# A change to a kernel

A Trainium2 kernel in raw Bass. Each change is traced through the code before it is run; then its result is given, and at the end why.

## The inputs

From the reference program:

~~~python
kernel_name = 'mk_adj_ffn_d1_adj_r2_8a59fe'
~~~

The reference program's inputs, by name, type and shape:

~~~text
x: float32 [8, 2048, 128]
adj: float32 [2048, 2048]
L0_gnn_W: float32 [128, 128]
L0_ffn_router_w: float32 [8, 128]
L0_ffn_w1: float32 [8, 128, 128]
L0_ffn_b1: float32 [8, 128]
L0_ffn_w2: float32 [8, 128, 128]
L0_ffn_b2: float32 [8, 128]
~~~

## The kernel

This version passes the check below. Parts that the changes do not touch are left out, as marked.

~~~python
import concourse.bass as bass
from concourse import mybir
from contextlib import ExitStack
FP32 = mybir.dt.float32
FP32R = mybir.dt.float32r
ALU = mybir.AluOpType
ACT = mybir.ActivationFunctionType
AX = mybir.AxisListType
P = 128
class Plan:
    pass
def wait(eng, semaphore, n):
    if not isinstance(n, int) or n > 0:
        eng.wait_ge(semaphore, n)
def block(m, k):
    return 16 * k + m if k < 8 else 16 * m + k - 120
def gnn_moe_kernel(nc, x, adj, gnn_w, router_w, w1, b1, w2, b2, out):
    B, N, D = x.shape
    E = router_w.shape[0]
    MB = N // P
    CW = 512
    Q = CW // P
    U = 2 * MB
    v = Plan()
    v.x, v.adj, v.gnn_w, v.router_w, v.w1, v.b1, v.w2, v.b2, v.out = x, adj, gnn_w, router_w, w1, b1, w2, b2, out
    v.B, v.N, v.D, v.E, v.MB, v.CW, v.Q, v.U = B, N, D, E, MB, CW, Q, U
    v.EPS = 1e-5
    assert D == P and MB == 16 and B == 2 * Q and E == 8
    v.s_dram = nc.dram_tensor("s_scratch", (MB, P, 2, MB, P), FP32, kind="Internal").ap()
    v.z_dram = nc.dram_tensor("z_scratch", (U, P, 2, CW), FP32, kind="Internal").ap()
    v.c_dram = nc.dram_tensor("c_scratch", (U, 3 * E, CW), FP32, kind="Internal").ap()
    v.res_dram = nc.dram_tensor("res_scratch", (U, P, CW), FP32, kind="Internal").ap()
    v.x_units = x.rearrange("(h q) (n p) f -> h n p q f", q=Q, p=P)
    v.out_units = out.rearrange("(h q) (n p) f -> h n p q f", q=Q, p=P)
    ctx = ExitStack()
    with ctx:
        limit = nc.sbuf_usable_end
        cursor = [nc.sbuf_base]
        def sb(name, shape, dt, at=None):
            c = cursor if at is None else at
            size = 4
            for n in shape[1:]:
                size *= n
            c[0] = (c[0] + 63) // 64 * 64
            t = nc.alloc_sbuf_tensor_at(name, shape, dt, offset=c[0])
            c[0] += size
            return t
        def sem(name):
            return ctx.enter_context(nc.semaphore(name))
        v.banks = [ctx.enter_context(nc.psum_tensor(f"bank{i}", [P, 512], FP32)) for i in range(8)]
        v.ident = sb("ident", [P, P], FP32)
        v.one_col = sb("one_col", [P, 1], FP32)
        v.neg_half = sb("neg_half", [P, MB], FP32)
        v.rev_iota = sb("rev_iota", [P, MB, E], FP32)
        v.gnn_w_sb = sb("gnn_w_sb", [P, P], FP32)
        v.mean_of = sb("mean_of", [P, P], FP32)
        v.rwt_sb = sb("rwt_sb", [P, E], FP32)
        v.b1_sb = sb("b1_sb", [P, E], FP32)
        v.d_inv = sb("d_inv", [P, MB], FP32)
        v.d_out = sb("d_out", [P, MB], FP32)
        v.deg_neg = sb("deg_neg", [P, MB], FP32)
        cursor[0] = (cursor[0] + 63) // 64 * 64
        tri_at = cursor[0]
        v.s_tri = sb("s_tri", [P, 136, P], FP32)
        v.y1 = [sb(f"y1_{m}", [P, 2, CW], FP32R, [tri_at + (128 - 8 * m) * P * 4]) for m in range(MB)]
        v.y1_whole = [sb(f"y1_whole{m}", [P, CW], FP32, [tri_at + (128 - 8 * m + 4) * P * 4]) for m in range(MB)]
        y0_at = cursor[0]
        v.y0_hi = sb("y0_hi", [P, MB, CW], FP32R)
        lo_at = cursor[0]
        v.y0_lo = sb("y0_lo", [P, MB, CW], FP32R)
        v.hw0 = sb("hw0", [P, MB, CW], FP32, [lo_at])
        stage_at = [0, 0]
        v.stage = [None, None]
        for i in range(2):
            stage_at[i] = cursor[0]
            v.stage[i] = sb(f"stage{i}", [P, 2, MB, P], FP32R)
        misc = cursor[0]
        v.low, v.up = [None] * 3, [None] * 3
        ends = [0, 0, 0]
        for i, start in enumerate((y0_at, misc, stage_at[1])):
            at = [start]
            v.low[i] = sb(f"low{i}", [P, N], FP32, at)
            v.up[i] = sb(f"up{i}", [P, MB - 1, P], FP32, at)
            ends[i] = at[0]
        assert ends[0] <= y0_at + (MB // 2) * CW * 4 and ends[2] <= stage_at[1] + 2 * N * 4
        setup_at = [ends[1]]
# ... lines 87 to 92 stand in the diff
        at = [setup_at[0]]
        v.x_raw = [sb(f"x_raw{i}", [P, Q, P], FP32, at) for i in range(2)]
        early = [stage_at[0]]
        v.x_raw += [sb(f"x_raw{i}", [P, Q, P], FP32, early) for i in (2, 3)]
        v.x_t = [sb(f"x_t{i}", [P, CW], FP32, at) for i in range(2)]
        v.x_stats = sb("x_stats", [P, Q, 6], FP32, at)
        v.x_mv = sb("x_mv", [P, Q, 3], FP32, at)
        v.x_var = sb("x_var", [P, U, Q], FP32, at)
        v.x_rstd = sb("x_rstd", [P, U, Q], FP32, at)
        v.y_scale = sb("y_scale", [P, MB, Q], FP32, at)
        assert at[0] <= limit, at
        late = at[0]
        at = [misc]
        v.x_res = sb("x_res", [P, Q, P], FP32, at)
        v.x1 = sb("x1", [P, Q, P], FP32, at)
        v.z = sb("z", [P, Q, P], FP32, at)
        v.res = sb("res", [P, Q, P], FP32, at)
        v.z_t = sb("z_t", [P, CW], FP32, at)
        v.z_hl = sb("z_hl", [P, 2, CW], FP32R, at)
        v.stats = sb("stats", [P, Q, 6], FP32, at)
        v.mv = sb("mv", [P, Q, 2], FP32, at)
        v.var_eps = sb("var_eps", [P, Q], FP32, at)
        v.rstd = sb("rstd", [P, Q], FP32, at)
        T = v.T = 4 * Q
        v.logits = sb("logits", [P, T, E], FP32, at)
        assert at[0] <= setup_at[0], at
        at = [at[0]]
        v.same = sb("same", [P, T, E], FP32, at)
        v.key = sb("key", [P, T, E], FP32, at)
        v.is_1st = sb("is_1st", [P, T, E], FP32, at)
        v.others = sb("others", [P, T, E], FP32, at)
        v.is_2nd = sb("is_2nd", [P, T, E], FP32, at)
        v.shifted = sb("shifted", [P, T, E], FP32, at)
        v.expo = sb("expo", [P, T, E], FP32, at)
        v.picked = sb("picked", [P, T, E], FP32, at)
        v.top = sb("top", [P, T], FP32, at)
        v.top_key = sb("top_key", [P, T], FP32, at)
        v.sum_all = sb("sum_all", [P, T], FP32, at)
        v.sum_top = sb("sum_top", [P, T], FP32, at)
        v.guarded = sb("guarded", [P, T], FP32, at)
        v.inv_top = sb("inv_top", [P, T], FP32, at)
        v.gate_parts = sb("gate_parts", [P, T, 32], FP32, at)
        assert at[0] <= setup_at[0], (at, setup_at)
        at = [late]
        v.gate_x = sb("gate_x", [P, T, 32], FP32, at)
        assert at[0] <= limit, (at, limit)
        at = [y0_at]
        v.w1_hi = sb("w1_hi", [P, E, P], FP32R, at)
        v.w1_lo = sb("w1_lo", [P, E, P], FP32R, at)
        v.w2_hi = sb("w2_hi", [P, E, P], FP32R, at)
        v.w2_lo = sb("w2_lo", [P, E, P], FP32R, at)
        v.w_raw = sb("w_raw", [P, 2, E, P], FP32, at)
        v.b2_raw = sb("b2_raw", [2 * E, P], FP32, at)
        v.b2_lo = sb("b2_lo", [E, P], FP32R, at)
        v.b2_parts = sb("b2_parts", [P, P], FP32R, at)
        v.z_e = [sb(f"z_e{i}", [P, 2, CW], FP32R, at) for i in range(2)]
        v.c_parts = [sb(f"c_parts{i}", [P, CW], FP32R, at) for i in range(2)]
        v.r_e = [sb(f"r_e{i}", [P, CW], FP32, at) for i in range(2)]
        v.o_t = sb("o_t", [P, CW], FP32, at)
        v.fin = [sb(f"fin{i}", [P, CW], FP32, at) for i in range(2)]
        v.c_all = [sb("c_all0", [P, E, CW], FP32, at), sb("c_all1", [P, E, CW], FP32, [stage_at[1]])]
        assert at[0] <= stage_at[0], at
        R = v.R = 4
        at = [tri_at]
        v.act_h = [sb(f"act_h{i}", [P, CW], FP32, at) for i in range(R)]
        v.gated = [sb(f"gated{i}", [P, CW], FP32, at) for i in range(R)]
        v.g_hi = [sb(f"g_hi{i}", [P, CW], FP32R, at) for i in range(R)]
        v.g_lo = [sb(f"g_lo{i}", [P, CW], FP32R, at) for i in range(R)]
        assert at[0] <= y0_at, at
        setup, graph, experts = setup_stage(nc, sem, v), graph_stage(nc, sem, v), expert_stage(nc, sem, v)
        with nc.Block() as block_:
            @block_.sync
            def _(sp):
                setup.sync(sp)
                graph.sync(sp)
                experts.sync(sp)
            @block_.gpsimd
            def _(pool):
                setup.gpsimd(pool)
                graph.gpsimd(pool)
# ... lines 173 to 188 left out
def project_program(nc, sem, v):
    Q, CW, MB = v.Q, v.CW, v.MB
    ps_x, ps_p = v.banks[4], [v.banks[5] if k % 2 or k >= v.MB else v.banks[3] for k in range(v.U)]
    pr = Plan()
# ... lines 193 to 195 left out
    pr.x_mv_done = x_mv_done = sem("x_mv_done")
# ... lines 197 to 199 left out
    pr.xt_turned = xt_turned = sem("xt_turned")
    pr.xt_copied = xt_copied = sem("xt_copied")
    hw_done = sem("hw_done")
    pr.hw_kept = hw_kept = sem("hw_kept")
# ... lines 204 to 207 left out
    pr.y1_lo_done = y1_lo_done = sem("y1_lo_done")
# ... lines 209 to 226 left out
    def statistics(dve, k):
# ... lines 228 to 232 left out
        for q in range(Q):
            last = dve.bn_aggr(out=v.x_mv[:, q, 0:2], in_=v.x_stats[:, q, :])
        last.then_inc(x_mv_done, 1)
        dve.wait_ge(x_mv_done, k + 1)
        dve.tensor_reduce(out=v.x_var[:, k, :], in_=v.x_mv[:, :, 1:3], axis=AX.X, op=ALU.add).then_inc(x_var_done, 1)
# ... lines 238 to 259 left out
    def turn_x(pe, k):
        pe.wait_ge(x_in[slot(k)], loads_until(k))
        wait(pe, xt_copied, k)
        for q in range(Q):
            last = pe.transpose(ps_x[:, q * P:(q + 1) * P], v.x_raw[slot(k)][:, q, :], v.ident[:, :])
        last.then_inc(xt_turned, 1)
    def copy_x(act, k):
        act.wait_ge(xt_turned, k + 1)
        wait(act, hw_done, k - 1)
        act.activation(v.x_t[k % 2][:, :], ps_x[:, :], ACT.Copy).then_inc(xt_copied, 1)
    def project(pe, k):
        pe.wait_ge(xt_copied, k + 1)
# ... lines 272 to 279 left out
        for q in range(Q):
            last = pe.matmul(ps_p[k][:, q * P:(q + 1) * P], v.x_t[k % 2][:, q * P:(q + 1) * P], v.gnn_w_sb[:, :],
                             start=True, stop=True)
        last.then_inc(hw_done, 1)
    def keep(act, k):
# ... lines 285 to 288 left out
        else:
            act.wait_ge(x_rstd_done, k + 1)
            for q in range(Q):
                last = act.activation(v.hw0[:, m, q * P:(q + 1) * P], ps_p[k][:, q * P:(q + 1) * P], ACT.Identity,
                                      scale=v.x_rstd[:, k, q:q + 1])
            last.then_inc(hw_kept, 1)
# ... lines 295 to 312 left out
        dve.tensor_tensor(out=v.y1[m][:, 1, :], in0=v.y1_whole[m][:, :],
                          in1=v.y1[m][:, 0, :].bitcast(FP32), op=ALU.subtract).then_inc(y1_lo_done, 1)
    pr.load, pr.average_w, pr.centre_w, pr.statistics, pr.invert = load, average_w, centre_w, statistics, invert
    pr.scale_kept, pr.scale_by_d, pr.turn_x, pr.copy_x, pr.project = scale_kept, scale_by_d, turn_x, copy_x, project
    pr.keep, pr.scale, pr.high, pr.low, pr.wait_scaled = keep, scale, high, low, wait_scaled
    return pr
def stage_program(nc, sem, v):
    MB, Q = v.MB, v.Q
    ps_t = [v.banks[2], v.banks[3]]
    st = Plan()
    diag_done = sem("diag_done")
    st.s_turned = s_turned = sem("s_turned")
    st.hi_made = hi_made = sem("hi_made")
    st.lo_made = lo_made = sem("lo_made")
    st.acc_done = sem("acc_done")
    st.stage_out = [sem(f"stage_out{i}") for i in range(2)]
    def column(u):
        return MB - 1 - u
    def n_groups(u):
        return (column(u) + Q - 1) // Q
    st.groups_before = [sum(n_groups(i) for i in range(u)) for u in range(MB + 1)]
    st.ops_before = [u + st.groups_before[u] for u in range(MB + 1)]
    ops_with = [st.ops_before[u] + 2 + g for u in range(MB) for g in range(n_groups(u))]
    def direct(u):
        n = column(u)
        if n < 8:
            return v.s_tri[:, 17 * n:16 * n + 16, :]
        return v.s_tri[:, 17 * n - 120:16 * 15 + n - 120 + 1:16, :]
    def diagonal(dve, u):
        n = column(u)
        dve.wait_ge(v.deg_step, v.deg_steps_until(n))
        b = block(n, n)
        dve.scalar_tensor_tensor(out=v.s_tri[:, b, :], in0=v.ident[:, :], scalar=v.deg_neg[:, n:n + 1],
                                 in1=v.s_tri[:, b, :], op0=ALU.mult, op1=ALU.add).then_inc(diag_done, 1)
    def high_direct(act, u):
        n = column(u)
        act.wait_ge(diag_done, u + 1)
        if u == 1:
            act.wait_ge(v.summed, v.all_groups)
        wait(act, st.acc_done, u - 1)
        wait(act, st.stage_out[u % 2], 16 * (u // 2))
        act.activation(v.stage[u % 2][:, 0, n:MB, :], direct(u), ACT.Copy).then_inc(hi_made, 1)
    def low_direct(dve, u):
        n = column(u)
        dve.wait_ge(hi_made, st.ops_before[u] + 1)
        dve.tensor_tensor(out=v.stage[u % 2][:, 1, n:MB, :], in0=direct(u),
                          in1=v.stage[u % 2][:, 0, n:MB, :].bitcast(FP32), op=ALU.subtract).then_inc(lo_made, 1)
    def turn_group(pe, u, g):
        n, G = column(u), st.groups_before[u] + g
        if G >= 2:
            pe.wait_ge(lo_made, ops_with[G - 2])
        for m in range(Q * g, min(Q * g + Q, n)):
            i = m - Q * g
            last = pe.transpose(ps_t[G % 2][:, i * P:(i + 1) * P], v.s_tri[:, block(n, m), :], v.ident[:, :])
        last.then_inc(s_turned, 1)
    def high_group(act, u, g):
        n, G = column(u), st.groups_before[u] + g
        a, b = Q * g, min(Q * g + Q, n)
        act.wait_ge(s_turned, G + 1)
        act.activation(v.stage[u % 2][:, 0, a:b, :].rearrange("p m f -> p (m f)"), ps_t[G % 2][:, 0:(b - a) * P],
                       ACT.Copy).then_inc(hi_made, 1)
    def low_group(dve, u, g):
        n, G = column(u), st.groups_before[u] + g
        a, b = Q * g, min(Q * g + Q, n)
        dve.wait_ge(hi_made, ops_with[G])
        dve.tensor_tensor(out=v.stage[u % 2][:, 1, a:b, :].rearrange("p m f -> p (m f)"),
                          in0=ps_t[G % 2][:, 0:(b - a) * P],
                          in1=v.stage[u % 2][:, 0, a:b, :].rearrange("p m f -> p (m f)").bitcast(FP32),
                          op=ALU.subtract).then_inc(lo_made, 1)
    st.n_groups, st.diagonal, st.high_direct, st.low_direct = n_groups, diagonal, high_direct, low_direct
    st.turn_group, st.high_group, st.low_group = turn_group, high_group, low_group
    return st
def setup_stage(nc, sem, v):
    E, MB, CW, Q, N = v.E, v.MB, v.CW, v.Q, v.N
    low, up, s_tri, ident = v.low, v.up, v.s_tri, v.ident
    low_in = [sem(f"low_in{i}") for i in range(9)]
    up_in = [sem(f"up_in{i}") for i in range(9)]
    consts_made = sem("consts_made")
    turned = sem("turned")
    summed = v.summed = sem("summed")
# ... lines 393 to 398 stand in the diff
    d_out_made = v.d_out_made = sem("d_out_made")
    y_hi_done = sem("y_hi_done")
    y_lo_done = v.y_lo_done = sem("y_lo_done")
    small_in = v.small_in = sem("small_in")
    v.small_loads = 3
    ROWS = list(range(MB - 1, -1, -1))
    SET = [r % 3 if r < 8 else 3 + (r - 8) % 6 for r in range(MB)]
    HALVES = [(2, 0), (2, 1), (0, 0), (0, 1), (1, 0), (1, 1)]
    FREED_BY = [None, None, None, 0, 1, 2, 3, 4, 5, 5, 6, 6, 7, 7, 8, 9]
    low = low + [v.low[i][:, h * N // 2:(h + 1) * N // 2] for i, h in HALVES]
# ... lines 409 to 422 stand in the diff
    v.all_groups = first_group[MB]
    def until_row(j):
# ... lines 425 to 432 stand in the diff
        return range(job_first[r], job_first[r + 1]) if 0 <= r < MB else range(0)
    def row_part(j, a, b):
        if a < 8:
            return s_tri[:, 16 * a + j:16 * (b - 1) + j + 1:16, :]
        return s_tri[:, 16 * j + a - 120:16 * j + b - 120, :]
    def sync(sp):
        for r, j in enumerate(ROWS):
            s = SET[r]
            for k in jobs(r):
                pr.load(sp, k)
            if r >= 3:
                sp.wait_ge(summed, first_group[FREED_BY[r] + 1])
            sp.dma_start(low[s][:, 0:(j + 1) * P], v.adj[j * P:(j + 1) * P, 0:(j + 1) * P]).then_inc(low_in[s], 16)
            if j:
                sp.dma_start(up[s][:, 0:j, :],
                             v.adj[0:j * P, j * P:(j + 1) * P].rearrange("(i p) n -> p i n", p=P)).then_inc(up_in[s], 16)
    def gpsimd(pool):
        pool.memset(ident[:, :], 0.0).then_inc(consts_made, 1)
        pool.memset(v.one_col[:, :], 1.0).then_inc(consts_made, 1)
        pool.memset(v.mean_of[:, :], 1.0 / P).then_inc(consts_made, 1)
        pool.memset(v.neg_half[:, :], -0.5).then_inc(consts_made, 1)
        pool.memset(v.col_sum[:, MB - 1, :], 0.0).then_inc(consts_made, 1)
        for e in range(E):
            pool.memset(v.rev_iota[:, :, e:e + 1], float(E - e)).then_inc(consts_made, 1)
        pool.wait_ge(consts_made, 5 + E)
        pool.affine_select(out=ident[:, :], in_=ident[:, :], compare_op=ALU.not_equal, fill=1.0,
                           base=0, pattern=[[-1, P]], channel_multiplier=1).then_inc(consts_made, 1)
        def add_columns(j):
            pool.wait_ge(relued, until_row(j))
            wait(pool, col_added, 14 - j)
            for a, b in ((0, min(j, 8)), (8, j)):
                if b > a:
                    into, row = v.col_sum[:, a:b, :], row_part(j, a, b)
                    if j == MB - 2:
                        last = pool.tensor_copy(into, row)
                    else:
                        last = pool.tensor_tensor(out=into, in0=into, in1=row, op=ALU.add)
# ... lines 470 to 476 stand in the diff
            if r < 4:
                pr.invert(pool, jobs(r))
# ... lines 479 to 485 stand in the diff
            if r == 10:
                root(0)
            if r == 14:
                root(1)
        root(2)
    def scalar(act):
        act.dma_start(v.gnn_w_sb[:, :], v.gnn_w).then_inc(small_in, 16)
        with nc.allow_non_contiguous_dma(reason="small transposed constants"):
            act.dma_start(v.rwt_sb[:, :], v.router_w.rearrange("e d -> d e")).then_inc(small_in, 16)
            act.dma_start(v.b1_sb[:, :], v.b1.rearrange("e h -> h e")).then_inc(small_in, 16)
        def relu(r, j, g):
            n = first_group[r] + g
            act.wait_ge(summed, n + 1)
            row = row_part(j, Q * g, min(Q * g + Q, j + 1))
            act.activation(row, row, ACT.Relu, accum_out=v.deg_low[:, j, g:g + 1]).then_inc(relued, 1)
        def y_high(m):
            act.wait_ge(d_ready, part_of(m) + 1)
            pr.wait_scaled(act, MB - 1 - m)
            if m < 8:
                act.wait_ge(summed, first_group[12])
            act.activation(v.y0_hi[:, m, :], v.hw0[:, m, :], ACT.Identity,
                           scale=v.d_inv[:, m:m + 1]).then_inc(y_hi_done, 1)
        act.wait_ge(zeroed, 1)
        for r, j in enumerate(ROWS):
            for k in jobs(r):
                pr.copy_x(act, k)
            for g in range(n_groups(j)):
                relu(r, j, g)
# ... lines 514 to 535 stand in the diff
    def tensor(pe):
        pe.wait_ge(consts_made, 6 + E)
        def turn(r, j, g):
            n = first_group[r] + g
            s = SET[r]
            if g == 0:
                same = [i for i in range(r + 1) if SET[i] == s]
                pe.wait_ge(low_in[s], 16 * len(same))
                if j:
                    pe.wait_ge(up_in[s], 16 * len([i for i in same if ROWS[i]]))
            if n >= 3:
                pe.wait_ge(summed, n - 2)
            for k in range(Q * g, min(Q * g + Q, j + 1)):
                src = up[s][:, k, :] if k < j else low[s][:, j * P:(j + 1) * P]
                i = k - Q * g
                last = pe.transpose(ps_a[n % 3][:, i * P:(i + 1) * P], src, ident[:, :])
# ... lines 552 to 571 stand in the diff
            for k in jobs(r):
                pr.turn_x(pe, k)
                if k:
# ... lines 575 to 596 stand in the diff
            s = SET[r]
            dve.wait_ge(turned, n + 1)
            a, b = Q * g, min(Q * g + Q, j + 1)
            dve.tensor_tensor(out=row_part(j, a, b),
                              in0=ps_a[n % 3][:, 0:(b - a) * P].rearrange("p (a f) -> p a f", f=P),
                              in1=low[s][:, a * P:b * P].rearrange("p (a f) -> p a f", f=P),
# ... lines 603 to 614 stand in the diff
            dve.scalar_tensor_tensor(out=v.deg_safe[:, a:b], in0=v.deg_raw[:, a:b], scalar=0.5, in1=v.deg_none[:, a:b],
                                     op0=ALU.mult, op1=ALU.add).then_inc(deg_step, 1)
            dve.wait_ge(deg_step, first + 4)
            dve.tensor_scalar(v.deg_neg[:, a:b], v.deg_safe[:, a:b], -2.0, None, ALU.mult).then_inc(deg_step, 1)
        def outward():
            dve.wait_ge(d_ready, len(PARTS))
            dve.tensor_scalar(v.d_out[:, :], v.d_inv[:, :], -0.5, None, ALU.mult).then_inc(d_out_made, 1)
        def y_low(m):
            dve.wait_ge(y_hi_done, MB - m)
            dve.scalar_tensor_tensor(out=v.y0_lo[:, m, :], in0=v.hw0[:, m, :], scalar=v.d_inv[:, m:m + 1],
                                     in1=v.y0_hi[:, m, :].bitcast(FP32), op0=ALU.mult,
                                     op1=ALU.subtract).then_inc(y_lo_done, 1)
        pr.centre_w(dve)
        for r, j in enumerate(ROWS):
            for k in jobs(r):
                pr.statistics(dve, k)
            for g in range(n_groups(j)):
                add(r, j, g)
# ... lines 633 to 654 stand in the diff
                st.low_group(dve, 1, SECOND_AT.index(m))
            if m == 3:
                outward()
    stage = Plan()
    stage.sync, stage.gpsimd, stage.tensor, stage.scalar, stage.vector = sync, gpsimd, tensor, scalar, vector
    return stage
def graph_stage(nc, sem, v):
    B, E, MB, CW, Q, U, T = v.B, v.E, v.MB, v.CW, v.Q, v.U, v.T
    ident, pr, st = v.ident, v.pr, v.st
    acc = [v.banks[0], v.banks[1]]
    ps_z, ps_r = v.banks[6], v.banks[7]
    acc_done = st.acc_done
    stage_in = [sem(f"stage_in{i}") for i in range(2)]
    evicted = sem("evicted")
    x_res_in = sem("x_res_in")
    x1_done = sem("x1_done")
    mv_done = sem("mv_done")
    var_done = sem("var_done")
    rstd_done = sem("rstd_done")
    z_done = sem("z_done")
    res_done = sem("res_done")
    zt_done = sem("zt_done")
    z_t_done = sem("z_t_done")
    z_hi_done = sem("z_hi_done")
    z_lo_done = sem("z_lo_done")
    logits_done = sem("logits_done")
    logits_copied = sem("logits_copied")
    route_step = sem("route_step")
    shift_done = sem("shift_done")
    exp_done = sem("exp_done")
    gate_done = sem("gate_done")
    gate_turned = sem("gate_turned")
    pad_made = sem("pad_made")
    res_out = [sem(f"res_out{h}") for h in range(2)]
    z_out = [sem(f"z_out{h}") for h in range(2)]
    gate_out = [sem(f"gate_out{h}") for h in range(2)]
    gate_last = sem("gate_last")
    v.acc_done = acc_done
    v.half_stores = [[(res_out[h], 16 * MB), (z_out[h], 16 * MB), (gate_out[h], 64 * MB - 256 * h)]
                     for h in range(2)]
    v.half_stores[1].append((gate_last, 256))
    STEPS_A, STEPS_B = 11, 6
    STEPS = STEPS_A + STEPS_B
    def half(u):
        return u // MB
    def node_block(u):
        return MB - 1 - u if u < MB else u - MB
    def unit(u):
        return MB * half(u) + node_block(u)
    def jobs(u):
        return [MB + 2 * (u - 8), MB + 2 * (u - 8) + 1] if 8 <= u < MB else []
    def store_gates(eng, batch):
        eng.wait_ge(gate_turned, batch + 1)
        for u in range(4 * batch, 4 * batch + 4):
            rows = v.c_dram[unit(u)].rearrange("e (q g t) -> g e q t", q=Q, g=4)
            for g in range(4):
                eng.dma_start(rows[g], v.gate_x[32 * g:32 * g + 3 * E, Q * (u % 4):Q * (u % 4) + Q, :]).then_inc(
                    gate_last if batch == U // 4 - 1 else gate_out[half(u)], 16)
    def landed(eng, sems, u):
        if u > MB:
            eng.wait_ge(sems[1], 16 * (u - MB))
        elif u > 0:
            eng.wait_ge(sems[0], 16 * u)
    def sync(sp):
        def store_stage(u):
            sp.wait_ge(st.lo_made, st.ops_before[u + 1])
            sp.dma_start(v.s_dram[node_block(u)], v.stage[u % 2][:, :, :, :].bitcast(FP32)).then_inc(st.stage_out[u % 2], 16)
        def load_stage(n):
            s = (n + 1) % 2
            sp.wait_ge(acc_done, MB + n - 1)
            if n == 2:
                for i in range(2):
                    sp.wait_ge(st.stage_out[i], 16 * 7)
            sp.dma_start(v.stage[s][:, :, :, :].bitcast(FP32), v.s_dram[n]).then_inc(stage_in[s], 16)
        def load_x(u):
            wait(sp, x1_done, u)
            sp.dma_start(v.x_res[:, :, :], v.x_units[half(u), node_block(u)]).then_inc(x_res_in, 16)
        def store_unit(u):
            sp.wait_ge(res_done, u + 1)
            sp.dma_start(v.res_dram[unit(u)], v.res[:, :, :].rearrange("p q f -> p (q f)")).then_inc(res_out[half(u)], 16)
# ... lines 735 to 739 left out
        for u in range(U):
# ... lines 741 to 745 left out
            for k in jobs(u + 1):
# ... lines 747 to 758 left out
    def tensor(pe):
        def turn_z(u):
            pe.wait_ge(z_done, u + 1)
            wait(pe, z_t_done, u)
            for q in range(Q):
                last = pe.transpose(ps_z[:, q * P:(q + 1) * P], v.z[:, q, :], ident[:, :])
            last.then_inc(zt_done, 1)
        def route(u):
            pe.wait_ge(z_t_done, u + 1)
            wait(pe, logits_copied, u)
            for q in range(Q):
                last = pe.matmul(ps_r[:, q * E:(q + 1) * E], v.z_t[:, q * P:(q + 1) * P], v.rwt_sb[:, :],
                                 start=True, stop=True)
            last.then_inc(logits_done, 1)
        def between(u, i):
            ks = jobs(u)
# ... lines 775 to 794 left out
        pe.wait_ge(v.relued, v.all_groups)
        for u in range(U):
# ... lines 797 to 808 left out
            for i, m in enumerate(order):
# ... lines 810 to 817 left out
                last = pe.matmul(out[:, :], s_lo, y_hi, start=False, stop=(i == MB - 1))
                if i == MB - 1:
                    last.then_inc(acc_done, 1)
                between(u, i + 1)
        v.tail_tensor = {5: [(turn_z, U - 1)], 7: [(route, U - 1)]}
    def scalar(act):
# ... lines 824 to 847 left out
        for u in range(U):
            ahead = u + 1 < MB
            ks = jobs(u)
# ... lines 851 to 869 left out
    def gpsimd(pool):
        def finish_unit(u):
# ... lines 872 to 876 left out
            for q in range(Q):
                last = pool.tensor_scalar(v.z[:, q, :], v.x1[:, q, :], v.mv[:, q, 0:1], v.rstd[:, q:q + 1],
                                          ALU.subtract, ALU.mult)
            last.then_inc(z_done, 1)
            pool.wait_ge(z_done, u + 1)
            landed(pool, res_out, u)
            pool.tensor_tensor(out=v.res[:, :, :], in0=v.x1[:, :, :], in1=v.z[:, :, :], op=ALU.add).then_inc(res_done, 1)
        pool.wait_ge(v.summed, v.all_groups)
        pool.memset(v.gate_parts[:, :, 3 * E:], 0.0).then_inc(pad_made, 1)
        for u in range(U):
            if u:
                finish_unit(u - 1)
            if jobs(u + 1):
                pr.invert(pool, jobs(u + 1))
                for k in jobs(u + 1):
# ... lines 892 to 898 left out
    def vector(dve):
        def mid(u):
            dve.wait_ge(evicted, u + 1)
            dve.wait_ge(x_res_in, 16 * (u + 1))
            dve.tensor_tensor(out=v.x1[:, :, :], in0=v.x1[:, :, :], in1=v.x_res[:, :, :], op=ALU.add).then_inc(x1_done, 1)
# ... lines 904 to 908 left out
            for q in range(Q):
                last = dve.bn_aggr(out=v.mv[:, q, :], in_=v.stats[:, q, :])
            last.then_inc(mv_done, 1)
            dve.wait_ge(mv_done, u + 1)
            dve.tensor_scalar(v.var_eps[:, :], v.mv[:, :, 1], v.EPS, None, ALU.add).then_inc(var_done, 1)
# ... lines 914 to 923 left out
        def pick(batch):
            first = STEPS * batch
            dve.wait_ge(logits_copied, 4 * batch + 4)
            for n, (values, chosen) in enumerate(((v.logits, v.is_1st), (v.others, v.is_2nd))):
                k = first + 6 * n
                dve.tensor_reduce(out=v.top[:, :], in_=values[:, :, :], axis=AX.X, op=ALU.max).then_inc(route_step, 1)
# ... lines 930 to 940 left out
                dve.tensor_reduce(out=v.top_key[:, :], in_=v.key[:, :, :], axis=AX.X, op=ALU.max).then_inc(route_step, 1)
# ... lines 942 to 945 left out
                if n == 0:
                    dve.scalar_tensor_tensor(out=v.others[:, :, :], in0=chosen[:, :, :], scalar=-3.0e38, in1=values[:, :, :],
                                             op0=ALU.mult, op1=ALU.add).then_inc(route_step, 1)
                    dve.wait_ge(route_step, k + 6)
        def weigh(batch):
            first = STEPS * batch + STEPS_A
            dve.tensor_tensor(out=v.same[:, :, :], in0=v.is_1st[:, :, :], in1=v.is_2nd[:, :, :],
                              op=ALU.add).then_inc(route_step, 1)
            dve.wait_ge(exp_done, batch + 1)
            dve.tensor_reduce(out=v.sum_all[:, :], in_=v.expo[:, :, :], axis=AX.X, op=ALU.add)
            dve.wait_ge(route_step, first + 1)
            dve.tensor_tensor(out=v.picked[:, :, :], in0=v.expo[:, :, :], in1=v.same[:, :, :],
                              op=ALU.mult).then_inc(route_step, 1)
            dve.wait_ge(route_step, first + 2)
            dve.tensor_reduce(out=v.sum_top[:, :], in_=v.picked[:, :, :], axis=AX.X, op=ALU.add).then_inc(route_step, 1)
            dve.wait_ge(route_step, first + 3)
            dve.scalar_tensor_tensor(out=v.guarded[:, :], in0=v.sum_all[:, :], scalar=1e-12, in1=v.sum_top[:, :],
                                     op0=ALU.mult, op1=ALU.max).then_inc(route_step, 1)
            dve.wait_ge(route_step, first + 4)
            dve.reciprocal(v.inv_top[:, :], v.guarded[:, :]).then_inc(route_step, 1)
            dve.wait_ge(route_step, first + 5)
# ... lines 967 to 969 left out
            dve.wait_ge(route_step, first + 6)
# ... lines 971 to 981 left out
        for u in range(U):
            ahead = u + 1 < MB
            ks = jobs(u)
# ... lines 985 to 999 left out
            for k in jobs(u + 1):
# ... lines 1001 to 1014 left out
def expert_stage(nc, sem, v):
    E, MB, CW, Q, U, R = v.E, v.MB, v.CW, v.Q, v.U, v.R
    ps_h = [v.banks[2], v.banks[3]]
    ps_o = [v.banks[0], v.banks[1]]
    ps_t = v.banks[5]
# ... lines 1020 to 1074 left out
    def load_unit(sp, h, s, u):
# ... lines 1076 to 1081 left out
        for half in range(2):
            first = half * E // 2
            wait(sp, gated_done, E * (u - 2) + first + E // 2 if not known else 0)
            sp.dma_start(v.c_all[s][:, first:first + E // 2, :],
                         unit_gates[:, first:first + E // 2, :].rearrange(
# ... lines 1087 to 1125 left out
    def tensor(pe):
# ... lines 1127 to 1147 left out
        def turn_out(u):
            pe.wait_ge(ot_copied, u + 1)
            wait(pe, fin_done, u)
            for q in range(Q):
                last = pe.transpose(ps_t[:, q * P:(q + 1) * P], v.o_t[:, q * P:(q + 1) * P], v.ident[:, :])
            last.then_inc(o_turned, 1)
# ... lines 1154 to 1203 left out
    def vector(dve):
# ... lines 1205 to 1216 left out
        def finish(u, s):
# ... lines 1218 to 1220 left out
            dve.tensor_tensor(out=v.fin[s][:, :], in0=ps_t[:, :], in1=v.r_e[s][:, :], op=ALU.add).then_inc(fin_done, 1)
# ... lines 1222 to 1254 left out
~~~

## The check

Each version is built for the chip and then run in the instruction-level simulator with its race detector on. The run must end, and the outputs must be finite and agree with the reference within bounds. A version can fail by a data race, a semaphore race, a deadlock, NaN or inf, wrong values, a read of memory that it has not written, or a refusal by the build. The simulator fills memory that was never written with NaN and refuses most reads of bytes that still belong to an earlier tile.

## Change 1, to the kernel above

~~~diff
--- before.py
+++ after.py
@@ -87,6 +87,7 @@
         v.col_sum = sb("col_sum", [P, MB, P], FP32, setup_at)
         v.deg_low = sb("deg_low", [P, MB, Q], FP32, setup_at)
         v.deg_row = sb("deg_row", [P, MB], FP32, setup_at)
+        v.deg_col = sb("deg_col", [P, MB], FP32, setup_at)
         v.deg_raw = sb("deg_raw", [P, MB], FP32, setup_at)
         v.deg_none = sb("deg_none", [P, MB], FP32, setup_at)
         v.deg_safe = sb("deg_safe", [P, MB], FP32, setup_at)
@@ -393,6 +394,7 @@
     relued = v.relued = sem("relued")
     col_added = sem("col_added")
     col_done = sem("col_done")
+    row_done = sem("row_done")
     zeroed = sem("zeroed")
     deg_step = v.deg_step = sem("deg_step")
     d_ready = v.d_ready = sem("d_ready")
@@ -409,14 +411,14 @@
     up = up + [v.up[i][:, h * MB // 2:h * MB // 2 + MB // 2 - 1, :] for i, h in HALVES]
     PARTS = [(8, 16), (3, 8), (0, 3)]
     STEPS = 5
-    LAST = 5
-    EARLY_AT = ((15, 14), (13, 12))
-    EARLY = 4
+    LAST = 9
+    EARLY_AT = ((15, 14), (13, 12), (11, 10))
     SECOND_AT = (7, 5, 3, 0)
-    JOBS = [2, 2, 2, 2, 1, 1, 1, 1, 1, 1, 1, 1, 0, 0, 0, 0]
+    JOBS = [2, 2, 2, 2, 2, 2, 1, 1, 1, 1, 0, 0, 0, 0, 0, 0]
     job_first = [sum(JOBS[:r]) for r in range(MB + 1)]
     ps_a = [v.banks[0], v.banks[1], v.banks[6]]
-    ps_d = [v.banks[2], v.banks[7], v.banks[4]]
+    ps_d = v.banks[2]
+    ps_k = v.banks[7][:, 0:8 * LAST].rearrange("p (k i) -> p k i", i=LAST)
     def n_groups(j):
         return j // Q + 1
     first_group = [sum(n_groups(j) for j in ROWS[:r]) for r in range(MB + 1)]
@@ -425,8 +427,8 @@
         return first_group[MB - j]
     def part_of(n):
         return [a <= n < b for a, b in PARTS].index(True)
-    v.deg_steps_until = lambda n: STEPS * part_of(n) + 5
-    v.deg_steps = STEPS * len(PARTS)
+    first_step = [0, STEPS, 2 * STEPS + 1]
+    v.deg_steps_until = lambda n: first_step[part_of(n)] + STEPS + (part_of(n) > 0)
     pr = v.pr = project_program(nc, sem, v)
     st = v.st = stage_program(nc, sem, v)
     def jobs(r):
@@ -470,7 +472,7 @@
             last.then_inc(col_added, 1)
         def root(p):
             a, b = PARTS[p]
-            pool.wait_ge(deg_step, STEPS * p + 4)
+            pool.wait_ge(deg_step, first_step[p] + 4 + (p > 0))
             pool.tensor_tensor(out=v.d_inv[:, a:b], in0=v.deg_safe[:, a:b], in1=v.neg_half[:, a:b],
                                op=ALU.pow).then_inc(d_ready, 1)
         for r, j in enumerate(ROWS):
@@ -479,7 +481,7 @@
             for k in jobs(r - 1):
                 if k < pr.KEPT_RAW:
                     pr.scale_kept(pool, k)
-            if 4 <= r < 12:
+            if r >= 4 and jobs(r):
                 pr.invert(pool, jobs(r))
             if LAST <= j <= MB - 2:
                 add_columns(j)
@@ -514,22 +516,23 @@
             for k in jobs(r):
                 if k:
                     pr.keep(act, k - 1)
-            if r == 12:
+            if r == 10:
                 pr.keep(act, MB - 1)
+            if r == 11:
                 act.wait_ge(pr.xt_turned, MB)
                 act.wait_ge(pr.x_mv_done, MB)
                 st.high_direct(act, 0)
                 for g in range(2):
                     st.high_group(act, 0, g)
-            if r == 13:
+            if r == 12:
                 for g in range(2, 4):
                     st.high_group(act, 0, g)
-            if r >= 14:
-                for m in EARLY_AT[r - 14]:
+            if r >= 13:
+                for m in EARLY_AT[r - 13]:
                     y_high(m)
-        for m in range(MB - 1 - EARLY, -1, -1):
+        for m in range(9, -1, -1):
             y_high(m)
-            if m == 10:
+            if m == 9:
                 st.high_direct(act, 1)
             if m in SECOND_AT:
                 st.high_group(act, 1, SECOND_AT.index(m))
@@ -552,20 +555,22 @@
             last.then_inc(turned, 1)
         def column_sum(k):
             pe.wait_ge(relued, until_row(MB - 1))
-            if part_of(k) == 2:
-                pe.wait_ge(pr.xt_copied, MB)
-            out = ps_d[part_of(k)][:, k:k + 1]
+            if k == 7:
+                pe.wait_ge(zeroed, 3)
+            out = ps_d[:, k:k + 1] if k >= 8 else ps_k[:, k, 0:1]
             if k < MB - 1:
                 last = pe.matmul(out, s_tri[:, block(MB - 1, k), :], v.one_col[:, :], start=True, stop=(k == MB - 2))
             if k <= MB - 3:
                 pe.wait_ge(col_added, 14 - max(k, LAST - 1))
             if k != MB - 2:
-                last = pe.matmul(out, v.col_sum[:, k, :], v.one_col[:, :], start=(k == MB - 1), stop=(k >= LAST - 1))
-            for j in range(LAST - 1, k, -1):
-                if j == k + 1:
-                    pe.wait_ge(relued, until_row(j))
-                last = pe.matmul(out, s_tri[:, block(j, k), :], v.one_col[:, :], start=False, stop=(j == k + 1))
+                last = pe.matmul(out, v.col_sum[:, k, :], v.one_col[:, :], start=(k == MB - 1), stop=True)
             last.then_inc(col_done, 1)
+        def row_sums(j):
+            pe.wait_ge(relued, until_row(j))
+            for k in range(min(j, 8)):
+                last = pe.matmul(ps_k[:, k, LAST - j:LAST - j + 1], s_tri[:, block(j, k), :], v.one_col[:, :],
+                                 start=True, stop=True)
+            last.then_inc(row_done, 1)
         pe.wait_ge(small_in, 16 * v.small_loads)
         pr.average_w(pe)
         for r, j in enumerate(ROWS):
@@ -575,22 +580,28 @@
                     pr.project(pe, k - 1)
             for g in range(n_groups(j)):
                 turn(r, j, g)
-            if j + 2 < MB:
+            if j + 2 >= 8 and j + 2 < MB:
                 column_sum(j + 2)
-            if r == 12:
+            if r in (8, 9, 10, 11):
+                for k in (7 - 2 * (r - 8), 6 - 2 * (r - 8)):
+                    column_sum(k)
+            if 1 <= j + 2 < LAST:
+                row_sums(j + 2)
+            if r == 10:
                 pr.project(pe, MB - 1)
+            if r == 11:
                 pe.wait_ge(deg_step, 2)
                 pe.wait_ge(pr.hw_kept, MB - 1)
                 for g in range(2):
                     st.turn_group(pe, 0, g)
-            if r == 13:
+            if r == 12:
                 for g in range(2, 4):
                     st.turn_group(pe, 0, g)
-        column_sum(1)
-        column_sum(0)
+        row_sums(1)
     def vector(dve):
         dve.memset(v.deg_low[:, :, :], 0.0).then_inc(zeroed, 1)
         dve.memset(v.x_mv[:, :, 2:3], v.EPS).then_inc(zeroed, 1)
+        dve.memset(v.banks[7][:, 0:8 * LAST], 0.0).then_inc(zeroed, 1)
         dve.wait_ge(zeroed, 2)
         def add(r, j, g):
             n = first_group[r] + g
@@ -603,12 +614,19 @@
                               op=ALU.add).then_inc(summed, 1)
         def degrees(p):
             a, b = PARTS[p]
-            first = STEPS * p
+            first = first_step[p]
             dve.wait_ge(relued, until_row(a))
             dve.tensor_reduce(out=v.deg_row[:, a:b], in_=v.deg_low[:, a:b, :], axis=AX.X, op=ALU.add).then_inc(deg_step, 1)
             dve.wait_ge(deg_step, first + 1)
             dve.wait_ge(col_done, MB - a)
-            dve.tensor_tensor(out=v.deg_raw[:, a:b], in0=ps_d[p][:, a:b], in1=v.deg_row[:, a:b], op=ALU.add).then_inc(deg_step, 1)
+            if p == 0:
+                dve.tensor_tensor(out=v.deg_raw[:, a:b], in0=ps_d[:, a:b], in1=v.deg_row[:, a:b], op=ALU.add).then_inc(deg_step, 1)
+            else:
+                dve.wait_ge(row_done, LAST - 1 - a)
+                dve.tensor_reduce(out=v.deg_col[:, a:b], in_=ps_k[:, a:b, :], axis=AX.X, op=ALU.add).then_inc(deg_step, 1)
+                first += 1
+                dve.wait_ge(deg_step, first + 1)
+                dve.tensor_tensor(out=v.deg_raw[:, a:b], in0=v.deg_col[:, a:b], in1=v.deg_row[:, a:b], op=ALU.add).then_inc(deg_step, 1)
             dve.wait_ge(deg_step, first + 2)
             dve.tensor_scalar(v.deg_none[:, a:b], v.deg_raw[:, a:b], 0.0, None, ALU.is_le).then_inc(deg_step, 1)
             dve.wait_ge(deg_step, first + 3)
@@ -633,22 +651,22 @@
             if r == 10:
                 degrees(0)
                 st.diagonal(dve, 0)
-            if r == 12:
+            if r == 11:
                 st.low_direct(dve, 0)
                 for g in range(2):
                     st.low_group(dve, 0, g)
-            if r == 13:
+            if r == 12:
                 for g in range(2, 4):
                     st.low_group(dve, 0, g)
-            if r == 15:
+            if r == 14:
                 degrees(1)
             if r >= 14:
                 for m in EARLY_AT[r - 14]:
                     y_low(m)
         degrees(2)
-        for m in range(MB - 1 - EARLY, -1, -1):
+        for m in range(11, -1, -1):
             y_low(m)
-            if m == 10:
+            if m == 9:
                 st.diagonal(dve, 1)
                 st.low_direct(dve, 1)
             if m in SECOND_AT:
~~~

### Trace

1. Hunks in order.
 - SBUF: `deg_col` [P,16] is added, 64 bytes.
 - Semaphore `row_done` is added.
 - Constants: LAST 5 to 9, three EARLY_AT pairs, new JOBS, `ps_d` becomes bank 2 alone, and `ps_k` is bank 7 columns 0 to 71 viewed as 8 by 9.
 - Step counts: `first_step` = [0, 5, 11], and `v.deg_steps` is removed.
 - Pool: the `root` threshold, the `invert` condition and the range of `add_columns`.
 - ACT: keep, high_direct, high_group and y_high each move a row earlier, and high_direct(1) moves to m == 9.
 - PE: `column_sum` is shortened and reordered, and `row_sums` is new. The xt_copied wait and the bank 4 output go.
 - DVE: bank 7 memset, a new reduce from PSUM in `degrees`, degrees(1) at r == 14, low_direct at r == 11.

2. Jobs. The sum is 12 + 4 = 16, so job_first[16] is 16. Job 15 falls at r = 9. PE then runs project(14) at r = 9 and project(15) at r = 10. ACT runs keep(14) at r = 9 and keep(15) at r = 10. Turn_group at r = 11 writes bank 3 for G = 1 after `hw_kept` >= 15, which covers keep(14), the last even job in bank 3. Its bank 2 write for G = 0 follows `deg_step` >= 2, which covers the degrees(0) read of bank 2.

3. Is every block counted once? `add_columns` runs for j = 14 to 9, six increments. For k <= 8, `14 - max(k, 8)` = 6, so all six are waited for. Column k < 8 takes block(15,k), the rows 9 to 14 through `col_sum`, and rows 8 down to k+1 through `row_sums` in slots 9-j = 1 to 8-k. `row_sums(8)` is issued at r = 9, `row_sums(2)` at r = 15, `row_sums(1)` after the loop. For k = 7 only slots 0 and 1 are written, and the rest hold the memset's zeros. The arithmetic is complete.

4. Accumulation bits. A `start=True` clears the whole bank's bits in the written quadrants, not the data, as the Trainium skill's PSUM page states. In `column_sum` the `start=True` matmul and the `start=False` matmul are adjacent on PE, so no other start comes between them. The zeros survive because only bits are cleared.

5. Does the memset precede the first PE write to bank 7? The first such write in the printed code is column_sum(7) at r = 8, behind `pe.wait_ge(zeroed, 3)`. The row_sums(8) write comes later on PE. The bank used by `average_w` is left out.

6. Column order. PE issues 15, 14, ..., 9, then 7, 6, then 8, then 5, 4, and so on. degrees(0) waits for `col_done` >= 8, and the eighth increment is column 7, not column 8. Can it read column 8 too early? Before degrees(0) the DVE runs add at r = 10, which waits `turned` for the r = 10 transposes. PE issues these after column_sum(8) at r = 9. The Trainium skill's TensorE page says matmuls complete in program order, and a transpose is a matmul, so that wait covers column 8. The wrong count is harmless.

7. Step counts. degrees(0) gives 5 increments. degrees(1) gives 6: row, col, raw, none, safe, neg. `first += 1` turns the following waits into 7, 8, 9 for part 1. deg_safe is increment 10, and root(1) waits 5 + 4 + 1 = 10. deg_safe in part 2 is increment 16, and root(2) waits 16. `deg_steps_until` gives 5, 11, 17. All agree. A left-out reader of `v.deg_steps` cannot be checked.

8. Y order. ACT makes y_high 15, 14 at r = 13, then 13, 12, then 11, 10, then 9 downward. DVE runs y_low 15, 14 at r = 14, 13, 12 at r = 15, then 11 downward, with waits MB - m. No number is skipped. Rows m < 8 keep `summed >= first_group[12]`, and low0/up0 are last used by SET 6 at r = 11. Diagonal(1) comes after y_low(9), whose y_high(9) ACT has issued before high_direct(1), so there is no cycle.

9. Deadlock at r = 11 and 12: PE turns groups 0 and 1 after deg_step 2. ACT copies and DVE subtracts at r = 11. At r = 12, G = 2 waits `lo_made` >= 2, supplied at DVE r = 11. This moves forward.

10. The new PSUM read. degrees(1) on DVE at r = 14 waits `col_done` >= 13 and `row_done` >= 9 - 1 - 3 = 5, that is rows 8, 7, 6, 5, 4. Columns 3 to 7 need exactly rows above 3, so the data are final. The instruction `tensor_reduce(out=v.deg_col[:, 3:8], in_=ps_k[:, 3:8, :]` reads columns 27 to 71 of bank 7.

11. What does PE do in bank 7 meanwhile? row_sums(3) at PE r = 14 writes columns 6, 15, 24. row_sums(2) at r = 15 writes 7 and 16. row_sums(1) writes column 8. The bytes are disjoint from the read, but the bank and all four quadrants are the same. The Trainium skill's PSUM page says a TensorE write and a VectorE read in one bank and quadrant at once collide even on disjoint columns, and that the guard must go by bank.

12. Is there any order between them? row_sums(3) waits `relued` for row 3, made at r = 12. row_sums(2) waits for row 2, made at r = 13. row_sums(1) waits for row 1, whose relu needs only the r = 14 add, issued on DVE before degrees(1). The turn at r = 15 waits `summed` >= n - 2, also an earlier add. None waits for the second increment of degrees(1). In the other direction, `row_done` >= 5 covers only row_sums(4) and before, and `turned` for r = 14 precedes row_sums(3) on PE. Neither side is ordered with the other.

13. Timing for row_sums(1): after the r = 14 add, ACT runs one relu and PE then issues its matmul. DVE in the same interval runs the deg_row reduce and then the bank 7 reduce. An overlap is plausible. The removed layout gave parts 0, 1 and 2 banks 2, 7 and 4, so such a pair did not arise there. degrees(2) waits `row_done` >= 8 and `col_done` 16, so its own read has no PE write outstanding.

14. Weighing. Coverage, zeroing, counts and the moved work hold on the printed lines. The open fault is the degrees(1) read of bank 7 against row_sums(3), (2) and (1), unordered in the same bank and quadrants. The forecast is a report of a PSUM bank conflict. The uncertainty is whether the check flags unordered bank sharing or only an actual overlap in time.

Verdict before the run: it fails with a data race (chance of passing: 27 in 100).

### Result

The version failed with a data race.

~~~text
PsumBankConflict: PSUM bank conflict (core 0): DVE READ(bank7) and the earlier PE WRITE(bank7) both use PSUM bank 7, partitions 0-31, and nothing orders them: the earlier instruction is PE instruction #345 and engine DVE is only synchronized with PE instructions through #339.
Prior Instruction I-2019 :  PE Matmult out=[dt.float32@bank7_set+16:[[512, 128], [1, 1]]] in=[dt.float32@one_col_50_set:[[1, 128], [1, 1]], dt.float32@s_tri_60_set+2304:[[17408, 128], [1, 128]]] start_tensor_calc=True stop_tensor_calc=True tile_size=(128, 128) tile_position=(0, 0)  update:S[row_done]++1
Current Instruction I-6165 : DVE TensorReduce wait:S[row_done]>=5 out=[dt.float32@deg_col_107_set+3:[[16, 128], [1, 5]]] in=[dt.float32@bank7_set+27:[[512, 128], [9, 5], [1, 9]]] op=AluOpType.add axis=AxisListType.X  update:S[deg_step]++1
~~~

## Trying a fix

Steps 10 to 12 found it. PE #345, at +16 from s_tri+2304, is block(2, 1), the last matmul of row_sums(2). The DVE read at bank7+27 is that of degrees(1), whose row_done >= 5 stops at row_sums(4). PE must wait for that read before row_sums(3).

~~~diff
--- before.py
+++ after.py
@@ -568,4 +568,6 @@
         def row_sums(j):
             pe.wait_ge(relued, until_row(j))
+            if j == PARTS[1][0]:
+                pe.wait_ge(deg_step, first_step[1] + 2)
             for k in range(min(j, 8)):
                 last = pe.matmul(ps_k[:, k, LAST - j:LAST - j + 1], s_tri[:, block(j, k), :], v.one_col[:, :],
~~~

PE waits for deg_step >= 7, the completion of the bank 7 reduce, before row_sums(3), and program order covers row_sums(2) and row_sums(1). degrees(1) needs row_done 5, col_done 13 and the r = 14 transposes, all issued earlier on PE, so no cycle arises. Increments 8 to 17 follow the seventh through DVE's own waits. A later fault in left-out lines may still show, such as a reader of the removed v.deg_steps. Chance of passing: 85 in 100.

The patched version passed the check.

The pass confirms that the wait orders the bank 7 read before PE's later writes there; the patched version was not run on a chip. The patch cures the fault and gives up the overlap of `degrees(1)`'s read with `row_sums(3)` and what follows on PE. "PE must wait" is too strong: separate banks would also do. The forecast's reader of `v.deg_steps` guessed at left-out lines, and the first run had already got past the build.

## Why change 1 failed

The deciding rule, in the message and in the Trainium skill's PSUM page, goes by bank and quadrant, not by bytes. Before the change part 2's sums went to bank 4, so no later matmul of the degree sums wrote part 1's bank 7. On a chip an overlap in time raises `PSUM_COLLISION` and may corrupt the read; whether it overlaps was not run.

The trace in hindsight. The forecast was right. Steps 10 to 12 decided it.

Step 1 is false in "keep, high_direct, high_group and y_high each move a row earlier": `pr.keep(act, MB - 1)` moves from r = 12 to r = 10, two rows. Step 7 is false in "the following waits into 7, 8, 9": they are 7, 8, 9 and 10.

The first result settles step 14's doubt: the check flags the pair because nothing orders it. It also shows that the build completed, so the removed `v.deg_steps` did not stop it. Step 5 left the bank of `average_w` open, on left-out lines; the patched version passed with that part unchanged. Step 13's overlap in time was a guess and remains not run.

To carry over. When results that were read in parts from separate PSUM banks are merged into one bank, check for each partial read that every access by another engine to that bank and quadrant, even at other columns, is ordered with it. A count that proves the read columns final does not order later writes to the bank.
